# A change to a kernel

A Trainium2 kernel in raw Bass. Each change is traced through the code before it is run; then its result is given, and at the end why.

## The inputs

From the reference program:

~~~python
kernel_name = 'mk_macaron_d1_jaxref_r8_c2b3c5'
~~~

The reference program's inputs, by name, type and shape:

~~~text
L0_attn_x: float32 [16, 256, 128]
L0_attn_Wq: float32 [128, 128]
L0_attn_bq: float32 [128]
L0_attn_Wk: float32 [128, 128]
L0_attn_bk: float32 [128]
L0_attn_Wv: float32 [128, 128]
L0_attn_bv: float32 [128]
L0_attn_Wo: float32 [128, 128]
L0_attn_bo: float32 [128]
L0_ffn_w1_w: float32 [512, 128]
L0_ffn_w1_s: float32 [512]
L0_ffn_w2_w: float32 [512, 128]
L0_ffn_w2_s: float32 [512]
L0_ffn_h1_w: float32 [512, 512]
L0_ffn_h1_s: float32 [512]
L0_ffn_h2_w: float32 [512, 512]
L0_ffn_h2_s: float32 [512]
L0_ffn_w3_w: float32 [128, 512]
L0_ffn_w3_s: float32 [128]
~~~

## The kernel

This version passes the check below. Parts that the changes do not touch are left out, as marked.

~~~python
from contextlib import ExitStack
import concourse.bass as bass
from concourse import mybir
F32 = mybir.dt.float32
F32R = mybir.dt.float32r
I32 = mybir.dt.int32
ALU = mybir.AluOpType
ACT = mybir.ActivationFunctionType
AX = mybir.AxisListType
P = 128
BANKS = 8
TOK = 512
TT = TOK // P
HT = 4
# ... lines 15 to 17 left out
NEWTON = 3
HEADS, HD = 16, 8
LANES, DEEP = 4, 4
RING = 4
# ... lines 22 to 35 stand in the diff
CREDIT = 2
W_CHUNKS = 11
C_W1, C_W2, C_H1, C_H2, C_W3 = 0, 1, 2, 6, 10
W_GROUPS = ((0, 1), (1, 2), (2, 3), (3, 5), (5, 7), (7, 9), (9, 11))
W_RAW = 3
def macaron_kernel(nc, x, w_ffn, w_att, s12, sg, s3, bqk, bv, bo, eye, sel, low_rows, out):
    NT = x.shape[0] // P
    NB = NT // TT
    NP = NB // 2
    NBATCH = x.shape[0] // SEQ
    NPAIR = NBATCH // 2
# ... lines 47 to 50 left out
    with ctx:
        def sb(name, shape, dt=F32, c=ctx):
            return c.enter_context(nc.sbuf_tensor(name, shape, dt))
        def sem(name):
            return ctx.enter_context(nc.semaphore(name))
        bank = [ctx.enter_context(nc.psum_tensor(f"bank{i}", [P, 512], F32)) for i in range(BANKS)]
        X = sb("X", [P, NT, P])
        WH = sb("WH", [P, W_CHUNKS, 512], F32R)
        WL = sb("WL", [P, W_CHUNKS, 512], F32R)
        WA = sb("WA", [P, 4, P])
        S12 = sb("S12", [P, 2, HT])
        SG = sb("SG", [P, 2, HT])
# ... lines 63 to 65 left out
        BV = sb("BV", [P, TT, P])
        BO = sb("BO", [P, P])
        EYE = sb("EYE", [P, P])
# ... lines 69 to 77 left out
        half = sb("half", [P, 8], I32)
# ... lines 79 to 82 left out
        xn = sb("xn", [P, 8, P])
# ... lines 84 to 86 left out
        x_hi = sb("x_hi", [P, 2, TOK], F32R, ffn)
        x_lo = sb("x_lo", [P, 2, TOK], F32R, ffn)
# ... lines 89 to 97 left out
        for n in (1, 2):
            act_hi[n] = sb(f"act{n}_hi", [P, 2, HT, TOK], F32R, ffn)
            act_lo[n] = sb(f"act{n}_lo", [P, 2, HT, TOK], F32R, ffn)
        yT = sb("yT", [P, 2, TOK], F32, ffn)
# ... lines 102 to 118 stand in the diff
        x_rest_in = sem("x_rest_in")
        eye_in = sem("eye_in")
        att_in = sem("att_in")
        w_in = [sem(f"w_in{k}") for k in range(len(W_GROUPS))]
# ... lines 123 to 140 left out
        xhi_done = sem("xhi_done")
# ... lines 142 to 148 left out
        hid_mm = sem("hid_mm")
        g_hi = sem("g_hi")
        g_lo = sem("g_lo")
        out_mm = sem("out_mm")
# ... lines 153 to 160 left out
        k_mm = sem("k_mm")
        v_mm = sem("v_mm")
        q_hi = sem("q_hi")
        q_lo = sem("q_lo")
# ... lines 165 to 170 stand in the diff
        max_done = sem("max_done")
        max_twice = sem("max_twice")
        max_cleared = sem("max_cleared")
        m_T = sem("m_T")
        m_hi = sem("m_hi")
        m_lo = sem("m_lo")
        b_mm = sem("b_mm")
        exp_done = sem("exp_done")
        pv_mm = sem("pv_mm")
        o_out = sem("o_out")
        o_tok = sem("o_tok")
        sums_inv = sem("sums_inv")
        o_norm = sem("o_norm")
        on_T = sem("on_T")
        on_T_sb = sem("on_T_sb")
        y_mm = sem("y_mm")
        att_added = sem("att_added")
# ... lines 188 to 192 left out
        XN1 = NB + NPAIR
        L1_TILES = HT * 2
        HID_TILES = HT * 4
        block = ctx.enter_context(nc.Block())
        def wait(eng, s, v):
            if not isinstance(v, int) or v > 0:
                eng.wait_ge(s, v)
# ... lines 200 to 210 left out
        def in_step(u, prev, own=True):
            at = [(0, u - SKEW)] if own else []
            if prev:
                at.append((1, u - SKEW + UNITS))
            return [(d, v) for d, v in at if 0 <= v < UNITS + 3]
        def q_of(ring):
# ... lines 217 to 222 stand in the diff
        def _(sp):
            def weights(k):
                a, b = W_GROUPS[k]
                sp.dma_start(raw_of(k), w_ffn[:, a:b, :]).then_inc(w_in[k], 16)
# ... lines 227 to 231 left out
            sp.dma_start(EYE[:, :], eye).then_inc(eye_in, 16)
            weights(2)
            for dst, src in ((S12[:, :, :], s12), (SG[:, :, :], sg), (S3[:, :], s3)):
                sp.dma_start(dst, src).then_inc(consts_in, 16)
# ... lines 236 to 238 left out
            for dst, src in ((BQK[:, :], bqk), (BO[:, :], bo.partition_broadcast(P)), (WA[:, :, :], w_att),
                             (xT[:, :].rearrange("p (j k) -> p j k", j=DEEP), sel), (LOW_ROWS[:, :], low_rows)):
                sp.dma_start(dst, src).then_inc(att_in, 16)
            for t in range(TT):
                sp.dma_start(BV[:, t, :], bv.partition_broadcast(P)).then_inc(att_in, 16)
# ... lines 244 to 252 left out
            def load_qk(ring):
                par, t0 = ring // 2, SEQ * (ring % 2)
# ... lines 255 to 258 left out
            sp.wait_ge(h_lo, NB * HT)
            load_qk(0)
            sp.wait_ge(hid_mm, NP * HID_TILES - L2_LAST)
# ... lines 262 to 265 left out
            def next_pair(i, par):
                write_qk(i + 2, par)
                for bb in range(2):
                    sp.wait_ge(b_mm, 2 * UNITS * i + UNITS * (bb + 1))
# ... lines 270 to 275 left out
            with sp.Fori(0, NP) as i:
                sp.wait_ge(x_added, NB + 2 * i + 2 + CREDIT)
                sp.dma_start(out_t[:, bass.ds(8 * i, 8), :], X[:, bass.ds(8 * i, 8), :]).then_inc(stored, 16)
            sp.wait_ge(stored, 16 * NP)
        @block.gpsimd
        def _(pool):
# ... lines 282 to 285 left out
            def rsqrt_steps(n, base, width=8):
# ... lines 287 to 289 left out
                for it in range(NEWTON):
                    last = it == NEWTON - 1
                    for step in range(4):
                        if step == 0:
                            ins = pool.tensor_tensor(a, y, y, op=ALU.mult)
                        elif step == 1:
                            ins = pool.tensor_tensor(a, a, v, op=ALU.mult)
                        elif step == 2:
                            ins = pool.tensor_tensor(a, a, C15[:, 0:width], op=ALU.add)
                        else:
                            ins = pool.tensor_tensor(y, y, a, op=ALU.mult)
                        if last and step == 3:
                            ins.then_inc(rstd_done, 1)
                        else:
                            k += 1
                            ins.then_inc(newton_step, 1)
                            pool.wait_ge(newton_step, base + k)
            K = 4 * NEWTON - 1
            def norms(first, last, width):
                with pool.Fori(first, last) as n:
                    rsqrt_steps(n, K * n, width)
            rsqrt_steps(0, 0)
            for k in range(2, len(W_GROUPS)):
                pool.wait_ge(w_hi, k + 1)
                pool.tensor_tensor(part_of(WL, k), raw_of(k), part_of(WH, k).bitcast(F32), op=ALU.subtract)\
# ... lines 315 to 320 stand in the diff
                pool.tensor_tensor(xs, xs, BO[:, :].unsqueeze(1).broadcast_to([P, 2, P]), op=ALU.add)\
                    .then_inc(bias_added, 1)
            def max_again(b, bb):
                for qt in range(2):
                    pool.wait_ge(max_done, UNITS * b + 8 * qt + 8)
                    by_lane = neg_max[:, bb, qt, :].rearrange("p (i r) -> p i r", i=LANES)
                    top = by_lane[:, :, 0:DEEP]
                    pool.tensor_tensor(by_lane[:, :, HEADS:HEADS + DEEP], top, by_lane[:, :, DEEP:2 * DEEP], op=ALU.add)\
# ... lines 329 to 352 left out
            norms(NORMS1 + 1, NORMS1 + NP, 8)
        @block.scalar
        def _(act):
            A = nc.scalar
            A.sem_inc(g_hi, CREDIT)
            A.sem_inc(exp_done, CREDIT)
# ... lines 359 to 367 stand in the diff
            def layer1(n0, between={}):
                for t in range(L1_TILES):
                    act.wait_ge(gate_mm, n0 + t + 1)
                    wait(act, h_lo, n0 + t - SLOTS + 1)
                    A.activation(silu[:, t % SLOTS, :], bank[GATE_BANKS[t]][:, :], ACT.Silu,
                                 scale=S12[:, 0, t % HT:t % HT + 1]).then_inc(silu_done, 1)
# ... lines 374 to 377 left out
            def hidden(n0, layer, j, between={}):
                for t in range(HT):
                    n = n0 + t
                    act.wait_ge(hid_mm, n + 1)
                    act.wait_ge(g_lo, n + 1)
                    A.activation(full[:, t, :], bank[4 + t % 2][:, :], ACT.Gelu,
                                 scale=SG[:, layer, t:t + 1])
                    A.activation(act_hi[1 + layer][:, j, t, :], bank[4 + t % 2][:, :], ACT.Gelu,
                                 scale=SG[:, layer, t:t + 1]).then_inc(g_hi, 1)
                    if t in between:
                        between[t]()
            def output(n, j):
                act.wait_ge(out_mm, n + 1)
                A.activation(yT[:, j, :], bank[6 + j][:, :], ACT.Copy, scale=S3H[:, 0:1]).then_inc(y_scaled, 1)
            def x_to_sbuf(q, of=6):
                act.wait_ge(a_xT, q + 1)
                A.activation(xT[:, :], bank[of][:, :], ACT.Copy).then_inc(a_xT_sb, 1)
            def high_q(q, of=7):
                act.wait_ge(q_mm, q + 1)
                wait(act, qk_written, WRITES * q)
                A.activation(qk[:, 0, :], bank[of][:, :], ACT.Identity, bias=BQK[:, 0:1]).then_inc(q_hi, 1)
            def high_k(q, of=6):
                act.wait_ge(k_mm, q + 1)
                A.activation(qk[:, 2, :], bank[of][:, :], ACT.Identity, bias=BQK[:, 1:2]).then_inc(k_hi, 1)
            def ffn_phase(f):
                t1, t2, nb = f * NB * HT, f * NP * HID_TILES, f * NB
                def body(i, first=False, more=True):
                    g = t2 + HID_TILES * i
                    into_att = f == 0 and not more
# ... lines 407 to 445 left out
                else:
                    layer1(t1, {3: lambda: o_to_sbuf(NBATCH - 1)})
                body(0, first=True)
                with act.Fori(1, NP - 1) as i:
                    body(i)
                body(NP - 1, more=False)
            ffn_phase(0)
# ... lines 453 to 495 stand in the diff
                att_body(2 * n)
                att_body(2 * n + 1)
            att_body(NPAIR - 2, ahead=False)
            att_body(NPAIR - 1, ahead=False)
            attend(NBATCH, own=False, steps=SKEW + 3)
            ffn_phase(1)
        @block.vector
        def _(dve):
            D = nc.vector
            D.sem_inc(g_lo, SLOTS)
            D.sem_inc(x_added, CREDIT)
# ... lines 507 to 522 left out
            def take_flag():
                dve.wait_ge(flag_sum, 1)
                D.tensor_copy(flag[:, :], bank[6][0:1, 0:1]).then_inc(flag_set, 1)
            def norm_steps(n, tile0, width=8, biased=0):
                def s_stats():
                    if biased:
                        dve.wait_ge(bias_added, biased)
                    for t in range(width):
                        ins = D.bn_stats(stats[:, t, :], X[:, bass.ds(tile0 + t, 1), :])
                    ins.then_inc(stats_done, 1)
                def s_moments():
                    dve.wait_ge(stats_done, n + 1)
                    D.memset(scrap[:, 0:1], 0.0)
                    for t in range(width):
                        ins = D.bn_aggr(moments[:, t, :], stats[:, t, :])
                    ins.then_inc(moments_done, 1)
# ... lines 539 to 547 left out
                def s_guess():
                    dve.wait_ge(half_done, n + 1)
                    D.tensor_scalar(rstd[:, 0:width].bitcast(I32), half[:, 0:width], -1.0,
                                    float(RSQRT_MAGIC), ALU.mult, ALU.add).then_inc(guess_done, 1)
                return [s_stats, s_moments, s_var, s_half, s_guess]
            def normalise(n, tile0, t0, width=4):
                dve.wait_ge(rstd_done, n + 1)
                for t in range(t0, t0 + width):
# ... lines 556 to 564 stand in the diff
                D.tensor_tensor(act_lo[0][:, t // HT, t % HT, :], silu[:, t % SLOTS, :],
                                act_hi[0][:, t // HT, t % HT, :].bitcast(F32), op=ALU.subtract)\
                    .then_inc(h_lo, 1)
            def layer1(n0, between={}):
                for t in range(L1_TILES):
                    dve.wait_ge(silu_done, n0 + t + 1)
                    dve.wait_ge(up_mm, n0 + t + 1)
                    D.scalar_tensor_tensor(out=silu[:, t % SLOTS, :], in0=bank[UP_BANKS[t]][:, :],
                                           scalar=S12[:, 1, t % HT:t % HT + 1], in1=silu[:, t % SLOTS, :],
                                           op0=ALU.mult, op1=ALU.mult).then_inc(h_full, 1)
# ... lines 575 to 578 left out
            def hidden(n0, layer, j, between=()):
                for t in range(HT):
                    dve.wait_ge(g_hi, n0 + t + 1 + CREDIT)
# ... lines 582 to 586 left out
            def residual(n, tile0, j):
                dve.wait_ge(y_back, n + 1)
                xs = X[:, bass.ds(tile0, TT), :]
                D.tensor_tensor(xs, bank[6 + j][:, :].rearrange("p (t d) -> p t d", t=TT), xs, op=ALU.add)\
                    .then_inc(x_added, 1)
            def low_qk(q, c, of=None):
                hi, lo, b = ((q_hi, q_lo, 7), (k_hi, k_lo, 6))[c // 2]
                b = of or b
                dve.wait_ge(hi, q + 1)
                D.scalar_tensor_tensor(out=qk[:, c + 1, :], in0=bank[b][:, :],
# ... lines 597 to 616 stand in the diff
                n0 = 32 * lane + 2 * jj
                D.tensor_reduce(neg_max[:, bb, qt, n0:n0 + 2],
                                bank[banks[u]][:, :].rearrange("p (h k) -> p h k", h=2), axis=AX.X,
                                op=ALU.max, negate=True).then_inc(max_done, 1)
            def split_max(b, bb):
# ... lines 622 to 644 stand in the diff
                def body(i, first=False, more=True, before_last=False):
# ... lines 646 to 653 stand in the diff
                    def first_step():
                        product_lo(t1 + L1_TILES * i, L1_TILES - 1)
                        for step in steps[1:2]:
# ... lines 657 to 660 left out
                    hidden(g, 0, 0, [first_step] + steps[2:])
                    hidden(g + HT, 0, 1, [lambda: None, lambda: low_qk(0, 0, 1), lambda: low_qk(0, 2, 2)]
# ... lines 663 to 698 left out
                if f == 0:
# ... lines 700 to 711 left out
                    D.tensor_scalar(S3H[:, :], S3[:, :], 0.5, None, ALU.mult).then_inc(s3_half, 1)
# ... lines 713 to 715 left out
                    dve.wait_ge(x_rest_in, 16 * (NP - 1))
# ... lines 717 to 721 left out
                body(0, first=True)
                with dve.Fori(1, NP - 2 if f == 0 else NP - 1) as i:
                    body(i)
                if f == 0:
                    body(NP - 2, before_last=True)
                body(NP - 1, more=False)
            ffn_phase(0)
            def attend(b, bb, prev=True, prev2=True, more=True, steps=(), norm=None, ahead=None, v_pair=None):
                for u in range(UNITS):
# ... lines 731 to 750 stand in the diff
                    if u == TOKENS and prev:
                        norm_o(b - 1)
                    if u == TOKENS + 1 and prev:
                        scale_o(b - 1)
            def att_body(i, par, ahead=True, more=True, first=False):
                if ahead:
                    q = i + 2
                    steps, norm = norm_steps(norm_of(q), 4 * q, 4), (norm_of(q), 4 * q, 4)
                elif not more:
# ... lines 760 to 768 stand in the diff
                att_body(2 * n, 0)
                att_body(2 * n + 1, 1)
            att_body(NPAIR - 2, 0, ahead=False)
# ... lines 772 to 778 stand in the diff
            T = nc.tensor
            T.sem_inc(pv_mm, CREDIT)
            MM = T.matmul
            def split_mm(dst, w, xs, general):
                todo = [(wh, part) for (wh, _), (xh, xl) in zip(w, xs) for part in (xh, xl)]
                if general:
                    todo += [(wl, part) for (_, wl), (xh, xl) in zip(w, xs) for part in (xh, xl)]
                for k, (a, b) in enumerate(todo):
                    ins = MM(dst, a, b, start=k == 0, stop=k == len(todo) - 1)
# ... lines 788 to 790 left out
            def layer1(n0, nblk, general, between={}):
                for t in range(L1_TILES):
# ... lines 793 to 795 left out
                    xs = [(x_hi[:, j, :], x_lo[:, j, :])]
                    last = n - 3 if t >= 3 else n - 2
                    if t != 2:
                        wait(pe, silu_done, last + 1)
                    split_mm(bank[GATE_BANKS[t]][:, :], [w_of(C_W1, t % HT)], xs, general).then_inc(gate_mm, 1)
                    if t != 2:
                        wait(pe, h_full, last + 1)
                    split_mm(bank[UP_BANKS[t]][:, :], [w_of(C_W2, t % HT)], xs, general).then_inc(up_mm, 1)
# ... lines 804 to 807 left out
            def hidden(n0, layer, j, ready_sem, ready, general, between={}):
                pe.wait_ge(ready_sem, ready)
                xs = inputs_of(layer, j)
                c0 = (C_H1, C_H2)[layer]
                for t in range(HT):
                    pe.wait_ge(g_hi, n0 + t + 1)
                    split_mm(bank[4 + t % 2][:, :], [w_of(c0 + k, t) for k in range(HT)], xs, general)\
                        .then_inc(hid_mm, 1)
                    if t in between:
                        between[t]()
            def output(nblk, j, g_ready, general):
# ... lines 819 to 828 stand in the diff
                for t in range(TT):
                    ins = T.transpose(bank[6 + j][:, P * t:P * t + P], yT[:, j, P * t:P * t + P], EYE[:, :])
                ins.then_inc(y_back, 1)
            def transpose_att(q, t0, to=6):
                pe.wait_ge(xn_done, NB + q + 1)
                for t in range(TT):
                    ins = T.transpose(bank[to][:, P * t:P * t + P], xn[:, t0 + t, :], EYE[:, :])
                ins.then_inc(a_xT, 1)
            def project_q(q, to=7):
                pe.wait_ge(a_xT_sb, q + 1)
                MM(bank[to][:, :], WA[:, 0, :], xT[:, :], start=True, stop=True).then_inc(q_mm, 1)
            def project_k(q, to=6):
                pe.wait_ge(a_xT_sb, q + 1)
                MM(bank[to][:, :], WA[:, 1, :], xT[:, :], start=True, stop=True).then_inc(k_mm, 1)
            def project_v(q, to=7):
                for t in range(TT):
                    ins = MM(bank[to][:, P * t:P * t + P], xT[:, P * t:P * t + P], WA[:, 2, :],
                             start=True, stop=True)
                ins.then_inc(v_mm, 1)
            def max_scores(b, par, bb, u, banks=A_BANKS):
                qt, jj, lane = a_unit(u)
                rows = slice(32 * lane, 32 * lane + 32)
                ahead = next(d for d in range(1, UNITS) if banks[u - d] == banks[u])
                wait(pe, max_done, UNITS * b + u - ahead + 1)
                for i in range(2):
                    ins = MM(bank[banks[u]][:, SEQ * i:SEQ * i + SEQ],
                             q_of(2 * par + bb)[rows, 2 * jj + i, P * qt:P * qt + P],
                             k_of(2 * par + bb)[rows, 2 * jj + i, :], start=True, stop=True)
                ins.then_inc(a_mm, 1)
# ... lines 858 to 880 stand in the diff
                pe.wait_ge(max_twice, 2 * b + 2)
                for qt in range(2):
                    ins = T.transpose(bank[6][:, P * qt:P * qt + P],
# ... lines 884 to 904 stand in the diff
                t1, t2, nb, nx = f * NB * HT, f * NP * HID_TILES, f * NB, f * XN1
                def body(i, first=False, more=True):
                    g = t2 + HID_TILES * i
                    hl = t1 + L1_TILES * i
                    into_att = f == 0 and not more
                    def tokens():
                        pe.wait_ge(h_full, hl + L1_TILES)
                        transpose_att(0, 0, 0)
                    def entry(*us):
                        for u in us:
# ... lines 915 to 921 stand in the diff
                    hidden(g, 0, 0, h_lo, hl + HT, general, {2: tokens} if into_att else {})
                    back = {} if first else {0: lambda: transpose_y(before, 0),
                                             1: lambda: transpose_y(before + 1, 1)}
                    def entry_q():
                        if not first:
                            transpose_y(before, 0)
                        project_q(0, 1)
                    def entry_k():
                        if not first:
# ... lines 931 to 935 left out
                    if more:
                        for j in range(2):
                            pe.wait_ge(x_added, nb + 2 * i - 1 + j + CREDIT)
# ... lines 939 to 942 left out
                    if more:
                        def output_a():
                            output(nb + 2 * i, 0, g + 3 * HT, general)
                            pe.wait_ge(g_hi, g + 4 * HT + CREDIT)
# ... lines 947 to 950 left out
                    else:
                        pe.wait_ge(x_added, nb + 2 * i + CREDIT)
                        output(nb + 2 * i, 0, g + 3 * HT, general)
                        if into_att:
                            pe.wait_ge(g_hi, NP * HID_TILES + CREDIT)
# ... lines 956 to 968 left out
                if f == 1:
                    b = NBATCH - 1
                    def tokens():
                        pe.wait_ge(xlo_done, NB + 2)
                        tokens_of_o(b)
                    layer1(t1, nb, general, {1: tokens, 3: lambda: transpose_o(b), 4: lambda: project_out(b)})
                    pe.wait_ge(att_added, NBATCH)
# ... lines 976 to 1000 left out
            def attend(b, pair, par, bb, prev=True, prev2=True, own=True, more=True, steps=UNITS,
                       ahead=None, v_pair=None):
                npar, nbb = (par, 1) if bb == 0 else (1 - par, 0)
                ppar, pbb = (par, 0) if bb == 1 else (1 - par, 1)
                if more:
                    of = pair + 1 - nbb
                    pe.wait_ge(qk_loaded[2 * npar + nbb], LOADS // 2 * (of - npar) + LOADS)
                for u in range(steps):
                    if more:
                        max_scores(b + 1, npar, nbb, u)
                    for d, v in in_step(u, prev, own):
                        at = (b - d, par, bb) if d == 0 else (b - d, ppar, pbb)
                        if d == 0 and v == 0:
                            pe.wait_ge(m_lo, b + 1)
                        if v < UNITS:
                            scores(*at, v)
                        if v >= 4 and v % 4 == 0:
# ... lines 1018 to 1058 stand in the diff
                att_body(2 * n, 0)
                att_body(2 * n + 1, 1)
            att_body(NPAIR - 2, 0, ahead=False)
            att_body(NPAIR - 1, 1, ahead=False, more=False)
            attend(NBATCH, NPAIR, 0, 0, own=False, more=False, steps=SKEW + 3)
            ffn_phase(1, low_weights)
def kernel(**inputs):
# ... lines 1066 to 1070 left out
    def columns(v):
        return v.reshape(-1, P).T
    def k_major(w):
        return w.T.reshape(-1, P, w.shape[0]).transpose(1, 0, 2)
# ... lines 1075 to 1080 stand in the diff
    ffn = [k_major(g[n]).reshape(P, -1, 512) for n in ("ffn_w1_w", "ffn_w2_w", "ffn_h1_w", "ffn_h2_w", "ffn_w3_w")]
    arrays = {
# ... lines 1083 to 1089 stand in the diff
        "bqk": np.stack([by_lane(g["attn_bq"]), by_lane(g["attn_bk"])], axis=1),
        "bv": g["attn_bv"],
        "bo": g["attn_bo"],
        "eye": np.eye(P, dtype=np.float32),
        "sel": sel,
        "low_rows": (row // HEADS % 2).astype(np.float32)[:, None],
# ... lines 1096 to 1103 left out
~~~

## The check

Each version is built for the chip and then run in the instruction-level simulator with its race detector on. The run must end, and the outputs must be finite and agree with the reference within bounds. A version can fail by a data race, a semaphore race, a deadlock, NaN or inf, wrong values, a read of memory that it has not written, or a refusal by the build. The simulator fills memory that was never written with NaN and refuses most reads of bytes that still belong to an earlier tile. The race detector takes semaphore waits and drains, with what follows from them, as order. Queue order serves between TensorE's matmuls and transposes, except in the row-tile case below; on another engine it does not order a compute instruction's write after an earlier compute instruction's read, whatever the distance. It also counts as data races, when nothing orders them, two engines on one PSUM bank and 32-partition quadrant, reads included; two matmuls from different row tiles of one tiling mode into one bank and quadrant; and two Pool instructions in which different Q7 cores both read or both write the same 16 partitions, the cores being counted from each operand's start partition. A wait on an engine's compute instruction covers its earlier compute instructions. Most reads of SBUF or PSUM bytes last written under another tensor's name are refused, padding included.

## Change 1, to the kernel above

~~~diff
--- before.py
+++ after.py
@@ -22,14 +22,17 @@
 SEQ = 256
 SCALE = HD ** -0.5
 VW = HD + 1
-VROW = 168
+GROUPS_OF_FOUR = HEADS // 4
+STEP_G, STEP_H = 137, 32
+VROW = GROUPS_OF_FOUR * STEP_G
 UNITS = 16
 GROUPS = 4
 SKEW = 4
-TOKENS = 12
+TOKENS = 14
 GATE_BANKS = (0, 1, 4, 0, 1, 4, 0, 1)
 UP_BANKS = (2, 3, 5, 2, 3, 5, 2, 3)
 A_BANKS = (0, 1, 5) * 4 + (0, 1, 5, 1)
+B_BANKS = (2, 3, 7) * 4 + (2, 3, 7, 3)
 ENTRY_BANKS = (0, 3, 1, 2) * 4
 PARTS_OF = ((0, 0, 1, 1), (0, 1, 0, 1))
 LOADS, WRITES = 16, 16 * 8
@@ -102,17 +105,18 @@
         ffn.close()
         att = ExitStack()
         qk = sb("qk", [P, 4, 2 * SEQ], F32R, att)
-        V = [sb(f"V{i}", [P, TT, VROW], F32, att) for i in range(2)]
-        below_ring = sb("below_ring", [P, 2240], F32, att)
+        V = [sb("V0", [P, TT, VROW], F32, att)]
+        below_ring = sb("below_ring", [P, 1392], F32, att)
         QK = sb("QK", [P, RING, 2, DEEP, SEQ], F32R, att)
         m_top = sb("m_top", [P, SEQ], F32R, att)
         m_parts = sb("m_parts", [P, 2, SEQ], F32R, att)
         after_silu = sb("after_silu", [P, 1760], F32, att)
         probs = sb("probs", [P, 8, 2 * SEQ], F32, att)
-        oT = sb("oT", [P, 4, SEQ], F32, att)
-        o_sum = sb("o_sum", [P, 2, HEADS], F32, att)
+        oT = sb("oT", [P, 2, SEQ], F32, att)
+        o_sum = sb("o_sum", [P, 2, 4, 4], F32, att)
         o_nat = sb("o_nat", [P, 2, P], F32, att)
         onT = sb("onT", [P, SEQ], F32, att)
+        V.append(sb("V1", [P, TT, VROW], F32, att))
         att.close()
         consts_in = sem("consts_in")
         x_in = sem("x_in")
@@ -165,6 +169,8 @@
         k_hi = sem("k_hi")
         k_lo = sem("k_lo")
         v_set = sem("v_set")
+        v_cleared = sem("v_cleared")
+        v_ready = sem("v_ready")
         qk_written = sem("qk_written")
         qk_loaded = [sem(f"qk_loaded{r}") for r in range(RING)]
         a_mm = sem("a_mm")
@@ -217,6 +223,9 @@
             return QK[:, RING - 1 - ring, 0, :, :]
         def k_of(ring):
             return QK[:, RING - 1 - ring, 1, :, :]
+        def v_block(v):
+            return v.rearrange("p (g r) -> p g r", r=STEP_G)[:, :, 0:4 * STEP_H]\
+                .rearrange("p g (h c) -> p g h c", c=STEP_H)
         def norm_of(q):
             return NP + q - 1
         @block.sync
@@ -315,6 +324,16 @@
                     .then_inc(w_lo_rest, 1)
             norms(1, NP + 1, 8)
             pool.wait_ge(rstd_done, NP + 1)
+            def clear_v(par):
+                pool.memset(V[par][:, :, :], 0.0).then_inc(v_cleared, 1)
+                pool.wait_ge(v_cleared, par + 1)
+                for t in range(TT):
+                    ins = pool.memset(v_block(V[par][:, t, :])[:, :, :, HD:VW], 1.0)
+                ins.then_inc(v_ready, 1)
+            pool.wait_ge(hid_mm, NP * HID_TILES - 3 * HT)
+            clear_v(0)
+            pool.wait_ge(out_mm, NB)
+            clear_v(1)
             def add_bias(b):
                 pool.wait_ge(att_added, b + 1)
                 xs = X[:, bass.ds(2 * b, 2), :]
@@ -359,9 +378,9 @@
             def weight_hi(k):
                 act.wait_ge(w_in[k], 16)
                 A.activation(part_of(WH, k), raw_of(k), ACT.Copy).then_inc(w_hi, 1)
-            def split_x(n, j):
+            def split_x(n, j, of=None):
                 act.wait_ge(xT_done, n + 1)
-                A.activation(x_hi[:, j, :], bank[6 + j][:, :], ACT.Copy).then_inc(xhi_done, 1)
+                A.activation(x_hi[:, j, :], bank[of or 6 + j][:, :], ACT.Copy).then_inc(xhi_done, 1)
             def product_hi(n0, t):
                 act.wait_ge(h_full, n0 + t + 1)
                 A.activation(act_hi[0][:, t // HT, t % HT, :], silu[:, t % SLOTS, :], ACT.Copy).then_inc(h_hi, 1)
@@ -453,43 +472,41 @@
             def exp_unit(b, v):
                 act.wait_ge(b_mm, UNITS * b + v + 1)
                 act.wait_ge(pv_mm, GROUPS * b + v // 4 - 2 + 1 + CREDIT)
-                A.activation(probs[:, v % 8, :], bank[2 + v % 2][:, :], ACT.Exp, scale=SCALE)\
+                A.activation(probs[:, v % 8, :], bank[B_BANKS[v]][:, :], ACT.Exp, scale=SCALE)\
                     .then_inc(exp_done, 1)
-            def evacuate_o(b, half):
-                act.wait_ge(pv_mm, GROUPS * b + 2 * half + 2 + CREDIT)
-                A.activation(oT[:, 2 * half:2 * half + 2, :], bank[4][:, :], ACT.Copy).then_inc(o_out, 1)
+            def evacuate_o(b):
+                act.wait_ge(pv_mm, GROUPS * b + GROUPS + CREDIT)
+                A.activation(oT[:, :, :], bank[4][:, :], ACT.Copy).then_inc(o_out, 1)
             def top_max(b):
                 act.wait_ge(m_T, b + 1)
                 A.activation(m_top[:, :], bank[6][:, 0:SEQ], ACT.Copy, scale=LOW_ROWS[:, 0:1]).then_inc(m_hi, 1)
             def o_to_sbuf(b):
                 act.wait_ge(on_T, b + 1)
                 A.activation(onT[:, :], bank[6][:, 0:SEQ], ACT.Copy).then_inc(on_T_sb, 1)
-            def attend(b, prev=True, own=True, steps=UNITS, ahead=None):
+            def attend(b, prev=True, prev2=True, own=True, steps=UNITS, ahead=None):
                 for u in range(steps):
                     for d, v in in_step(u, prev, own):
                         if v < UNITS:
                             exp_unit(b - d, v)
-                        if v == 10:
-                            evacuate_o(b - d, 0)
                         if v == UNITS + 2:
-                            evacuate_o(b - d, 1)
+                            evacuate_o(b - d)
                     if u == 1 and own:
                         top_max(b)
-                    if u == 5 and ahead is not None:
+                    if u == 4 and prev2:
+                        o_to_sbuf(b - 2)
+                    if u == 7 and ahead is not None:
                         x_to_sbuf(ahead)
-                    if u == 7 and ahead is not None:
-                        high_q(ahead)
                     if u == 8 and ahead is not None:
-                        high_k(ahead)
-                    if u == 15 and own and prev:
-                        o_to_sbuf(b - 1)
+                        high_q(ahead, 6)
+                    if u == 10 and ahead is not None:
+                        high_k(ahead, 6)
                     if u == 5 and not own:
                         act.wait_ge(qk_written, WRITES * NPAIR)
                         split_x(NB, 0)
-                        split_x(NB + 1, 1)
+                        split_x(NB + 1, 1, 5)
             def att_body(i, ahead=True, first=False):
-                attend(2 * i, prev=not first)
-                attend(2 * i + 1, ahead=i + 2 if ahead else None)
+                attend(2 * i, prev=not first, prev2=not first)
+                attend(2 * i + 1, prev2=not first, ahead=i + 2 if ahead else None)
             att_body(0, first=True)
             att_body(1)
             with act.Fori(1, NPAIR // 2 - 1) as n:
@@ -556,9 +573,9 @@
                     ins = D.tensor_scalar(xn[:, t:t + 1, :], X[:, bass.ds(tile0 + t - t0, 1), :],
                                           moments[:, t, 0:1], rstd[:, t:t + 1], ALU.subtract, ALU.mult)
                 ins.then_inc(xn_done, 1)
-            def low_x(n, j):
+            def low_x(n, j, of=None):
                 dve.wait_ge(xhi_done, n + 1)
-                D.tensor_tensor(x_lo[:, j, :], bank[6 + j][:, :], x_hi[:, j, :].bitcast(F32), op=ALU.subtract)\
+                D.tensor_tensor(x_lo[:, j, :], bank[of or 6 + j][:, :], x_hi[:, j, :].bitcast(F32), op=ALU.subtract)\
                     .then_inc(xlo_done, 1)
             def product_lo(n0, t):
                 dve.wait_ge(h_hi, n0 + t + 1)
@@ -597,20 +614,14 @@
                                        scalar=BQK[:, c // 2:c // 2 + 1], in1=qk[:, c, :].bitcast(F32),
                                        op0=ALU.add, op1=ALU.subtract).then_inc(lo, 1)
             def set_v(q, par, of=7):
+                dve.wait_ge(v_ready, par + 1)
                 dve.wait_ge(v_mm, q + 1)
                 for t in range(TT):
                     ins = D.tensor_tensor(
-                        V[par][:, t, 0:HEADS * VW].rearrange("p (h v) -> p h v", v=VW)[:, :, 0:HD],
-                        bank[of][:, P * t:P * t + P].rearrange("p (h v) -> p h v", v=HD),
-                        BV[:, t, :].rearrange("p (h v) -> p h v", v=HD), op=ALU.add)
+                        v_block(V[par][:, t, :])[:, :, :, 0:HD],
+                        bank[of][:, P * t:P * t + P].rearrange("p (g h v) -> p g h v", h=4, v=HD),
+                        BV[:, t, :].rearrange("p (g h v) -> p g h v", h=4, v=HD), op=ALU.add)
                 ins.then_inc(v_set, 1)
-            def clear_v():
-                for par in range(2):
-                    D.memset(V[par][:, :, :], 0.0).then_inc(v_set, 1)
-                dve.wait_ge(v_set, 2)
-                for par in range(2):
-                    ones_of = V[par][:, :, 0:HEADS * VW].rearrange("p t (h v) -> p t h v", v=VW)
-                    D.memset(ones_of[:, :, :, HD:VW], 1.0).then_inc(v_set, 1)
             def max_unit(b, bb, u, banks=A_BANKS):
                 dve.wait_ge(a_mm, UNITS * b + u + 1)
                 qt, jj, lane = a_unit(u)
@@ -622,23 +633,28 @@
                 dve.wait_ge(m_hi, b + 1)
                 D.tensor_tensor(m_parts[:, bb, :], bank[6][:, 0:SEQ], m_top[:, :].bitcast(F32),
                                 op=ALU.subtract).then_inc(m_lo, 1)
-            def o_of(qt):
-                return bank[6 + qt][:, :].rearrange("p (h v) -> p h v", v=32)
+            def o_of(r):
+                return bank[6][:, :].rearrange("p (q r h c) -> p q r h c", q=2, r=2, c=STEP_H)[:, :, r, :, :]
+            def o_rows(s0, s1):
+                return o_nat[:, :, :].rearrange("p q (h s v) -> p q h s v", h=4, v=HD)[:, :, :, s0:s1, :]
             def norm_o(b):
+                dve.wait_ge(o_tok, b + 1)
+                packed = o_of(0)[:, :, :, 0:3 * VW].rearrange("p q h (s v) -> p q h s v", v=VW)
+                D.reciprocal(o_sum[:, :, :, 0:3], packed[:, :, :, :, HD])
+                D.reciprocal(o_sum[:, :, :, 3], o_of(1)[:, :, :, HD]).then_inc(sums_inv, 1)
+            def scale_o(b):
+                dve.wait_ge(sums_inv, b + 1)
+                packed = o_of(0)[:, :, :, 0:3 * VW].rearrange("p q h (s v) -> p q h s v", v=VW)
                 for qt in range(2):
-                    dve.wait_ge(o_tok, 2 * b + qt + 1)
-                    D.reciprocal(o_sum[:, qt, :], o_of(qt)[:, :, HD]).then_inc(sums_inv, 1)
-            def scale_o(b):
-                for qt in range(2):
-                    dve.wait_ge(sums_inv, 2 * b + qt + 1)
-                    D.tensor_tensor(o_nat[:, qt, :].rearrange("p (h v) -> p h v", v=HD),
-                                    o_of(qt)[:, :, 0:HD],
-                                    o_sum[:, qt, :].unsqueeze(2).broadcast_to([P, HEADS, HD]),
-                                    op=ALU.mult).then_inc(o_norm, 1)
+                    D.tensor_tensor(o_rows(0, 3)[:, qt, :, :, :], packed[:, qt, :, :, 0:HD],
+                                    o_sum[:, qt, :, 0:3].unsqueeze(3).broadcast_to([P, 4, 3, HD]), op=ALU.mult)
+                D.tensor_tensor(o_rows(3, 4)[:, :, :, 0, :], o_of(1)[:, :, :, 0:HD],
+                                o_sum[:, :, :, 3].unsqueeze(3).broadcast_to([P, 2, 4, HD]), op=ALU.mult)\
+                    .then_inc(o_norm, 1)
             def add_att(b, tile0):
                 dve.wait_ge(y_mm, b + 1)
                 xs = X[:, bass.ds(tile0, 2), :]
-                D.tensor_tensor(xs, bank[7][:, 0:SEQ].rearrange("p (t d) -> p t d", t=2), xs, op=ALU.add)\
+                D.tensor_tensor(xs, bank[6][:, 0:SEQ].rearrange("p (t d) -> p t d", t=2), xs, op=ALU.add)\
                     .then_inc(att_added, 1)
             def ffn_phase(f):
                 t1, t2, nb, n0 = f * NB * HT, f * NP * HID_TILES, f * NB, f * NORMS1
@@ -646,8 +662,6 @@
                     g = t2 + HID_TILES * i
                     into_att = f == 0 and not more
                     n, tile0 = n0 + i + 1, 8 * i + 8
-                    if into_att:
-                        clear_v()
                     steps = norm_steps(n, tile0) if more else []
                     for step in steps[0:1]:
                         step()
@@ -731,20 +745,20 @@
                     if more:
                         max_unit(b + 1, 1 - bb, u)
                     if u == 2:
-                        if prev2:
-                            add_att(b - 2, 2 * b - 4)
                         split_max(b, bb)
+                    if u == 5 and prev2:
+                        add_att(b - 2, 2 * b - 4)
                     if u == 3 and norm is not None:
                         n, tile0, width = norm
                         normalise(n, tile0, 0)
                         if width > 4:
                             normalise(n, tile0 + 4, 4)
-                    if u == 5 and v_pair is not None:
-                        set_v(*v_pair)
+                    if u == 9 and v_pair is not None:
+                        set_v(*v_pair, 6)
                     if u == 8 and ahead is not None:
-                        low_qk(ahead, 0)
-                    if u == 9 and ahead is not None:
-                        low_qk(ahead, 2)
+                        low_qk(ahead, 0, 6)
+                    if u == 11 and ahead is not None:
+                        low_qk(ahead, 2, 6)
                     if u >= 7:
                         for step in steps[u - 7:u - 6]:
                             step()
@@ -760,9 +774,9 @@
                     steps, norm = norm_steps(NORMS1, 0, biased=4), (NORMS1, 0, 8)
                 else:
                     steps, norm = (), None
-                attend(2 * i, 0, prev=not first, prev2=not first, steps=steps)
-                attend(2 * i + 1, 1, prev2=not first, more=more, norm=norm, ahead=i + 2 if ahead else None,
+                attend(2 * i, 0, prev=not first, prev2=not first, steps=steps,
                        v_pair=(i + 1, 1 - par) if more else None)
+                attend(2 * i + 1, 1, prev2=not first, more=more, norm=norm, ahead=i + 2 if ahead else None)
             att_body(0, 0, first=True)
             att_body(1, 1)
             with dve.Fori(1, NPAIR // 2 - 1) as n:
@@ -772,7 +786,7 @@
             att_body(NPAIR - 1, 1, ahead=False, more=False)
             add_att(NBATCH - 2, 2 * NBATCH - 4)
             low_x(NB, 0)
-            low_x(NB + 1, 1)
+            low_x(NB + 1, 1, 5)
             ffn_phase(1)
         @block.tensor
         def _(pe):
@@ -819,10 +833,10 @@
                 pe.wait_ge(g_lo, g_ready + SLOTS)
                 split_mm(bank[6 + j][:, :], [w_of(C_W3, k) for k in range(HT)], inputs_of(2, j), general)\
                     .then_inc(out_mm, 1)
-            def transpose_x(nx, j):
+            def transpose_x(nx, j, to=None):
                 pe.wait_ge(xn_done, nx + 1)
                 for t in range(TT):
-                    ins = T.transpose(bank[6 + j][:, P * t:P * t + P], xn[:, 4 * j + t, :], EYE[:, :])
+                    ins = T.transpose(bank[to or 6 + j][:, P * t:P * t + P], xn[:, 4 * j + t, :], EYE[:, :])
                 ins.then_inc(xT_done, 1)
             def transpose_y(nblk, j):
                 pe.wait_ge(y_scaled, nblk + 1)
@@ -858,23 +872,24 @@
             def scores(b, par, bb, v):
                 jj, kt, lane = b_unit(v)
                 rows = slice(32 * lane, 32 * lane + 32)
-                pe.wait_ge(exp_done, UNITS * b + v - 1 + CREDIT)
+                last = next(d for d in range(1, UNITS) if B_BANKS[v - d] == B_BANKS[v])
+                wait(pe, exp_done, UNITS * b + v - last + 1 + CREDIT)
                 for i in range(2):
-                    dst = bank[2 + v % 2][:, SEQ * i:SEQ * i + SEQ]
+                    dst = bank[B_BANKS[v]][:, SEQ * i:SEQ * i + SEQ]
                     MM(dst, k_of(2 * par + bb)[rows, 2 * jj + i, P * kt:P * kt + P],
                        q_of(2 * par + bb)[rows, 2 * jj + i, :], start=True, stop=False)
                     ins = MM(dst, SEL[rows, 2 * jj + i, :], m_parts[rows, bb, :], start=False, stop=True)
                 ins.then_inc(b_mm, 1)
             def weigh(b, par, bb, g, kt):
                 pe.wait_ge(exp_done, UNITS * b + 4 * g + 2 * kt + 2 + CREDIT)
-                if kt == 0 and g % 2 == 0:
-                    wait(pe, o_out, 2 * b + g // 2)
+                if kt == 0 and g == 0:
+                    wait(pe, o_out, b)
                 for h in range(4):
-                    col = VW * (4 * g + h)
-                    ins = MM(bank[4][32 * h:32 * h + 32, SEQ * (g % 2):SEQ * (g % 2) + SEQ],
+                    col = STEP_H * h + (4 * STEP_H * g if g < 3 else STEP_G * g)
+                    ins = MM(bank[4][32 * h:32 * h + 32, SEQ * (g // 3):SEQ * (g // 3) + SEQ],
                              V[par][:, 2 * bb + kt, col:col + 32],
                              probs[:, (4 * g + 2 * kt + h % 2) % 8, SEQ * (h // 2):SEQ * (h // 2) + SEQ],
-                             start=kt == 0, stop=kt == 1, tile_position=(0, 32 * h))
+                             start=kt == 0 and g in (0, 3), stop=kt == 1 and g >= 2, tile_position=(0, 32 * h))
                 if kt == 1:
                     ins.then_inc(pv_mm, 1)
             def max_rows(b, bb):
@@ -884,21 +899,21 @@
                                       neg_max[:, bb, qt, :], EYE[:, :])
                 ins.then_inc(m_T, 1)
             def tokens_of_o(b):
-                pe.wait_ge(o_out, 2 * b + 2)
+                pe.wait_ge(o_out, b + 1)
                 for qt in range(2):
-                    for g in range(4):
-                        ins = T.transpose(bank[6 + qt][:, P * g:P * g + P], oT[:, g, P * qt:P * qt + P],
-                                          EYE[:, :])
-                    ins.then_inc(o_tok, 1)
+                    for r in range(2):
+                        ins = T.transpose(bank[6][:, SEQ * qt + P * r:SEQ * qt + P * r + P],
+                                          oT[:, r, P * qt:P * qt + P], EYE[:, :])
+                ins.then_inc(o_tok, 1)
             def transpose_o(b):
-                pe.wait_ge(o_norm, 2 * b + 2)
+                pe.wait_ge(o_norm, b + 1)
                 for qt in range(2):
                     ins = T.transpose(bank[6][:, P * qt:P * qt + P], o_nat[:, qt, :], EYE[:, :])
                 ins.then_inc(on_T, 1)
             def project_out(b):
                 pe.wait_ge(on_T_sb, b + 1)
                 for qt in range(2):
-                    dst = bank[7][:, P * qt:P * qt + P]
+                    dst = bank[6][:, P * qt:P * qt + P]
                     ins = MM(dst, onT[:, P * qt:P * qt + P], WA[:, 3, :], start=True, stop=True)
                 ins.then_inc(y_mm, 1)
             def ffn_bodies(f, general):
@@ -915,7 +930,7 @@
                             if u == 0:
                                 pe.wait_ge(qk_loaded[0], LOADS)
                             if u == 1:
-                                pe.wait_ge(v_set, 4 + 1)
+                                pe.wait_ge(v_set, 1)
                             max_scores(0, 0, 0, u, ENTRY_BANKS)
                     pe.wait_ge(h_full, hl + 6)
                     before = nb + 2 * i - 2
@@ -1018,41 +1033,51 @@
                             weigh(*at, v // 4 - 1, 0)
                         if v >= 6 and v % 4 == 2:
                             weigh(*at, v // 4 - 1, 1)
-                    if u == 1 and prev2:
+                    if u == 1 and own:
+                        if prev2:
+                            pe.wait_ge(o_norm, b - 1)
+                        elif prev:
+                            pe.wait_ge(v_set, pair + 2)
+                        max_rows(b, bb)
+                    if u == 4 and prev2:
+                        if own:
+                            pe.wait_ge(m_lo, b + 1)
+                        else:
+                            pe.wait_ge(o_norm, b - 1)
+                        transpose_o(b - 2)
+                    if u == 5 and prev2:
                         project_out(b - 2)
-                    if u == 1 and own:
-                        if not prev2:
-                            pe.wait_ge(m_lo, b) if prev else pe.wait_ge(k_lo, 2)
-                        max_rows(b, bb)
-                    if u == 5 and not own:
+                    if u == steps - 1 and not own:
                         pe.wait_ge(att_added, b - 1)
                         transpose_x(XN1, 0)
-                        transpose_x(XN1 + 1, 1)
-                    if u == 4 and v_pair is not None:
-                        pe.wait_ge(att_added, b - 1) if prev2 else pe.wait_ge(q_lo, 2)
-                        project_v(v_pair)
-                    if u == 5 and ahead is not None:
+                        transpose_x(XN1 + 1, 1, 5)
+                    if u == 9 and v_pair is not None:
+                        if prev2:
+                            pe.wait_ge(att_added, b - 1)
                         pe.wait_ge(m_lo, b + 1)
-                        transpose_att(ahead, 0)
+                        project_v(v_pair, 6)
                     if u == 7 and ahead is not None:
-                        pe.wait_ge(v_set, 4 + v_pair + 1)
-                        project_q(ahead)
+                        if prev2:
+                            pe.wait_ge(att_added, b - 1)
+                        pe.wait_ge(m_lo, b + 1)
+                        pe.wait_ge(v_set, pair + 2)
+                        transpose_att(ahead, 0, 6)
                     if u == 8 and ahead is not None:
-                        project_k(ahead)
+                        project_q(ahead, 6)
+                    if u == 10 and ahead is not None:
+                        pe.wait_ge(q_lo, ahead + 1)
+                        project_k(ahead, 6)
                     if u == TOKENS and own and prev:
                         if ahead is not None:
                             pe.wait_ge(k_lo, ahead + 1)
-                        else:
-                            pe.wait_ge(m_lo, b + 1)
-                            if v_pair is not None:
-                                pe.wait_ge(v_set, 4 + v_pair + 1)
+                        elif v_pair is not None:
+                            pe.wait_ge(v_set, v_pair + 1)
+                        elif prev2:
+                            pe.wait_ge(att_added, b - 1)
                         tokens_of_o(b - 1)
-                    if u == 15 and own and prev:
-                        transpose_o(b - 1)
             def att_body(i, par, ahead=True, more=True, first=False):
-                attend(2 * i, i, par, 0, prev=not first, prev2=not first)
-                attend(2 * i + 1, i, par, 1, prev2=not first, more=more, ahead=i + 2 if ahead else None,
-                       v_pair=i + 1 if more else None)
+                attend(2 * i, i, par, 0, prev=not first, prev2=not first, v_pair=i + 1 if more else None)
+                attend(2 * i + 1, i, par, 1, prev2=not first, more=more, ahead=i + 2 if ahead else None)
             att_body(0, 0, first=True)
             att_body(1, 1)
             with pe.Fori(1, NPAIR // 2 - 1) as n:
@@ -1075,6 +1100,8 @@
     def by_lane(v):
         v = v.reshape(*v.shape[:-1], 2, 2, 2, 2, HD)
         return np.moveaxis(v, (-4, -2, -1, -5, -3), (-5, -4, -3, -2, -1)).reshape(*v.shape[:-5], P)
+    def packed_rows(w):
+        return w.reshape(4, 4, HD, -1).transpose(1, 0, 2, 3).reshape(P, -1)
     row = np.arange(P)
     sel = np.zeros((P, DEEP, P), np.float32)
     sel[row[row % HEADS < DEEP], row[row % HEADS < DEEP] % HEADS, :] = 1.0
@@ -1083,7 +1110,7 @@
         "x": x.reshape(-1, P),
         "w_ffn": np.concatenate(ffn, axis=1),
         "w_att": np.stack([by_lane(g["attn_" + n].T) for n in ("Wq", "Wk")]
-                          + [g["attn_" + n].T for n in ("Wv", "Wo")], axis=1),
+                          + [g["attn_Wv"].T, packed_rows(g["attn_Wo"].T)], axis=1),
         "s12": np.stack([columns(g["ffn_w1_s"]), columns(g["ffn_w2_s"])], axis=1),
         "sg": np.stack([columns(g["ffn_h1_s"]), columns(g["ffn_h2_s"])], axis=1),
         "s3": columns(g["ffn_w3_s"]),
~~~

### Trace

1. Hunks in order.
- Constants: `VROW` 168 → 4·137 = 548; `TOKENS` 14; `B_BANKS` over banks 2, 3, 7.
- SBUF: `V0` grows and `below_ring` shrinks to 1392; `oT` is [P,2,256]; `V1` moves to the end.
- New semaphores `v_cleared`, `v_ready`; new view `v_block`.
- Pool takes over `clear_v`, gated by `hid_mm` and `out_mm`.
- ACT: Exp reads `B_BANKS[v]`; one `evacuate_o` per batch; new step numbers; bank 6 for q and k; bank 5 for `split_x(NB + 1)`.
- DVE: `set_v` through `v_block`; packed `norm_o` and `scale_o`; `add_att` from bank 6; `v_pair` moves to the even batch.
- PE: `scores` and `weigh` re-indexed; all side jobs on bank 6; waits rewritten.
- Host: `packed_rows` on Wo.

2. Does the ring move? Before: 2·4·168 + 2240 = 3584 floats below `QK`. After: 4·548 + 1392 = 3584. `QK`, `m_top` and `probs` keep their addresses. Past `probs`, `oT` loses 512 floats and `V1` adds 2192, a net 6720 bytes. The FFN allocation lines are left out, so no total can be formed.

3. `V0` covers bytes 8192 to 16960 of the shared region, after the 8 KiB `qk`. In printed order `x_hi` and `x_lo` take the first 8 KiB; the next FFN tensors are left out. The clear waits `hid_mm >= NP*16 - 12`, which follows `h_lo >= hl + HT` on PE. With the `h_full >= hl + L1_TILES` wait in `tokens`, which PE passes before the last of these tiles, it covers `product_lo` tiles 0 to 5 of the last body but not tiles 6 and 7, which read `silu`. Whether `V0` overlaps a live `silu` slot depends on the lines left out. `V1` waits `out_mm >= NB`, the last phase-0 `output` matmul, which comes after every read of `act_hi` and `act_lo`.

4. Pool pairs in `clear_v`: the zero memset increments `v_cleared`, and the wait precedes the ones memsets. All operands start at partition 0 with 128 partitions, so each core keeps its own 16. `set_v` waits `v_ready >= par + 1`, giving 1 for V0 and 2 for V1, each value from one increment. `weigh` for pair p follows a PE wait on `v_set`: 1 at entry, then `pair + 2` at u=1 or u=7 of the odd batch, or `v_pair + 1` at u=14.

5. Packing. `v_block` puts head (g,h) at 137g + 32h, with the one at +8. For g<3, `col` = 32h + 128g, so the values sit at window offset 9g (0, 9, 18, last column 26 < 32). Can another head intrude? For g=1, group 0's last head ends at column 104, below 128, and head (1,h−1) ends at 137+32h−24, below the window start 128+32h. For g=2, head (1,3) ends at 241 < 256. For g=3, `col` = 411+32h, and the last window ends at 539 ≤ 548. The remaining columns hold zeros.

6. Accumulation in bank 4. The order is g0kt0 (start), g0kt1, g1, g2, then g3kt0 (start, columns 256 to 511). The Trainium skill, "PSUM — Partial Sum Buffer", states that a first matmul clears the written-bits of the whole bank on its quadrants and leaves the data. g3's start comes after g2kt1 in program order, so columns 0 to 255 are complete and are only read afterwards. Each h has its own quadrant. `evacuate_o` waits `pv_mm >= 4b + 4 + 2`, and the next g0 waits `o_out >= b`.

7. Output order. After the transposes, bank 6 holds (qt, r, h, c). `o_nat` column 32h + 8s + v holds head 4s + h. `packed_rows` reshapes Wo.T as (g,h,v) and swaps to (h,g,v), giving row 32h+8g+v. These match. `packed[:, :, :, :, HD]` has three free dims, and each op has one PSUM input.

8. `B_BANKS` reuse. v=0 (bank 2): index −4 gives 2, so last=4 and the wait is 16b−3+2, the Exp of unit 16b−4. v=1: last=2. v=2: last=4. v=15: last=2. For b=0 the values are −1, 2, 1 for v=0, 1, 2 (v=1: 1−2+1+2 = 2; v=2: 2−4+1+2 = 1). Both positive values are below or at the preset credit of 2 and order nothing.

9. First use of bank 7 by `scores(0, v=2)` at u=6. The earlier users are phase-0 `residual` on DVE (bank 6+j) and possibly the entry projections. PE waits `m_lo >= 1` at v=0 and `max_done` in `max_scores`. Both are DVE increments issued after `ffn_phase(0)`, and a wait covers the engine's earlier instructions. ACT's phase-0 reads precede `top_max(0)`, which `m_lo` follows.

10. Bank 6 chain for an even batch b≥2:
- `max_rows` waits `o_norm >= b−1`, that is `scale_o(b−2)` at u=15 of batch b−1.
- `top_max` precedes `split_max` through `m_hi`.
- `transpose_o` waits `m_lo`; `project_out` waits `on_T_sb`; `add_att` waits `y_mm`.
- With a `v_pair`, `project_v` waits `att_added >= b−1` and `tokens_of_o` waits `v_set`; in the last pair, which has none, `tokens_of_o` waits `att_added`.

Odd batch: `transpose_att` waits `att_added`; `project_q` waits `a_xT_sb`; `project_k` waits `q_lo`; `tokens_of_o` waits `k_lo`. Without `ahead` it waits `att_added`.

11. First trips. The diff removes `pe.wait_ge(k_lo, 2)` before `max_rows(0)`. For b=0, `prev` and `prev2` are false, so no wait stands at u=1 itself. Earlier in the same step `max_scores(1, u=1)` waits `max_done >= 16+1−ahead+1`. `A_BANKS[1]` = 1 and index −1 is 1, so ahead=2 and the wait is 16, the last entry `max_unit`. At u=0 PE waits `qk_loaded[1]`. `max_rows` waits `max_twice >= 2`, which follows `max_done >= 16`. Whether `low_qk(1, 2)` reads bank 6 and precedes that DVE unit is in lines left out. For b=1, `v_set >= 2` covers `set_v(1)` on bank 6.

12. `xT` hazard. `project_v(i+1)` at batch 2i reads `xT` of pair i+1, written at batch 2i−1 (the entry writes pair 1). The overwrite `x_to_sbuf(i+2)` follows `a_xT`, which is issued after `project_v` on PE. Does `V[1−par]` still have readers at u=9? Its last `weigh` is at v=18, u=6, for batch 2i−1. `set_v` waits `v_mm`, from a later PE instruction. `oT` is rewritten after `pv_mm` of batch b at u=6 of b+1, later on PE than `tokens_of_o(b−1)` at u=14. `o_sum` and `o_nat` rewrites follow `o_tok`, which comes after PE's `o_norm` wait.

13. Cycles. DVE `add_att` at u=5 needs PE u=5, which needs ACT u=4, which needs PE u=4 and `m_lo` from DVE u=2. `low_qk(…, 2)` at u=11 needs ACT u=10, which needs PE u=10 and `q_lo` from DVE u=8. Every dependence in these two chains points to an earlier or equal step.

14. Tail. PE u=1 has `own` false. At u=4 it waits `o_norm >= NBATCH−1`, then runs `project_out`. At u=6 it waits `att_added`, then writes banks 6 and 5. Bank 5's last reader is `max_unit` of the last batch, before `add_att` on DVE. ACT blocks at u=5 in `split_x` until `xT_done`. PE's `weigh` at u=6 needs `exp_done` through unit 15, which ACT runs at u=3, so no cycle forms. In phase 1 `tokens` waits `xlo_done >= NB + 2`, covering bank 6. Gate t=2 writes bank 4 after `o_out`, through `tokens_of_o` at t=1. Bank 5 at t=2 is covered the same way. `att_added >= NBATCH` follows.

15. Weighing. No fault follows from the printed lines. The riskiest new access is `tokens_of_o` and its neighbours sharing bank 6, closed by the `v_set`, `k_lo` and `att_added` waits at `u == TOKENS`. Two points rest on lines left out: the overlap of the Pool clears with FFN tensors, and the removed `k_lo` wait. Either would show as a data race. The forecast is a pass.

Verdict before the run: it passes the check (chance of passing: 62 in 100).

### Result

The version passed the check. It also gave the right result on a Trainium2 chip.

## Why change 1 passed

A near version failed with a data race:

~~~text
PsumBankConflict: PSUM bank conflict (core 0): Activation READ(bank4) and the earlier PE WRITE(bank4) both use PSUM bank 4, partitions 0-31, and nothing orders them: the earlier instruction is PE instruction #988 and engine Activation is only synchronized with PE instructions through #981.
Prior Instruction I-6776 :  PE Matmult wait:S[exp_done]>=16 out=[dt.float32@bank4_set+256:[[512, 32], [1, 256]]] in=[dt.float32@probs_set+2048:[[4096, 128], [1, 256]], dt.float32@V0_set+411:[[2192, 128], [1, 32]]] start_tensor_calc=True stop_tensor_calc=False tile_size=(128, 32) tile_position=(0, 0) 
[cut]
~~~

From that version to this one (the hunks that bear on the fault; 11 others are left out):

~~~diff
--- before.py
+++ after.py
@@ -475,7 +475,7 @@
                 A.activation(probs[:, v % 8, :], bank[B_BANKS[v]][:, :], ACT.Exp, scale=SCALE)\
                     .then_inc(exp_done, 1)
-            def evacuate_o(b, half):
-                act.wait_ge(pv_mm, GROUPS * b + half + 3 + CREDIT)
-                A.activation(oT[:, half, :], bank[4][:, SEQ * half:SEQ * half + SEQ], ACT.Copy).then_inc(o_out, 1)
+            def evacuate_o(b):
+                act.wait_ge(pv_mm, GROUPS * b + GROUPS + CREDIT)
+                A.activation(oT[:, :, :], bank[4][:, :], ACT.Copy).then_inc(o_out, 1)
             def top_max(b):
                 act.wait_ge(m_T, b + 1)
@@ -483,17 +483,17 @@
             def o_to_sbuf(b):
                 act.wait_ge(on_T, b + 1)
-                A.activation(onT[:, :], bank[6][:, SEQ:2 * SEQ], ACT.Copy).then_inc(on_T_sb, 1)
-            def attend(b, prev=True, own=True, steps=UNITS, ahead=None):
+                A.activation(onT[:, :], bank[6][:, 0:SEQ], ACT.Copy).then_inc(on_T_sb, 1)
+            def attend(b, prev=True, prev2=True, own=True, steps=UNITS, ahead=None):
                 for u in range(steps):
                     for d, v in in_step(u, prev, own):
                         if v < UNITS:
                             exp_unit(b - d, v)
-                        if v == UNITS - 1:
-                            evacuate_o(b - d, 0)
                         if v == UNITS + 2:
-                            evacuate_o(b - d, 1)
+                            evacuate_o(b - d)
                     if u == 1 and own:
                         top_max(b)
-                    if u == 6 and ahead is not None:
+                    if u == 4 and prev2:
+                        o_to_sbuf(b - 2)
+                    if u == 7 and ahead is not None:
                         x_to_sbuf(ahead)
                     if u == 8 and ahead is not None:
@@ -886,7 +884,5 @@
                 pe.wait_ge(exp_done, UNITS * b + 4 * g + 2 * kt + 2 + CREDIT)
                 if kt == 0 and g == 0:
-                    wait(pe, o_out, 2 * b - 1)
-                if kt == 0 and g == 3:
-                    wait(pe, o_out, 2 * b)
+                    wait(pe, o_out, b)
                 for h in range(4):
                     col = STEP_H * h + (4 * STEP_H * g if g < 3 else STEP_G * g)
~~~

The weak spot is bank 4, where PE writes and ACT reads. `weigh` packs groups 0 to 2 into columns 0:256 and group 3 into 256:512. The deciding rule comes from the message and from the Trainium skill, "PSUM — Partial Sum Buffer", which agree: two engines on one bank and quadrant collide even on disjoint columns.

The near version copied half 0 at `v == UNITS - 1`, after `pv_mm >= GROUPS * b + half + 3 + CREDIT`, which is 5 for b=0 and covers groups 0 to 2 only. Group 3 waited `o_out >= 2 * b`, which covers only the previous batch and is skipped at b=0. The matmul I-6776 is `weigh` with b=0, g=3, kt=0, h=0: `exp_done` 12+2+2 = 16, V0 offset 137·3 = 411, probs slot 4 at 2048, output at +256. The ACT instruction is cut from the message; it is likely `evacuate_o(0, 0)`. The near version on the chip: not run.

The same matmul stands in the passing version. There one copy runs at `v == UNITS + 2` behind `act.wait_ge(pv_mm, GROUPS * b + GROUPS + CREDIT)`, 6 for b=0, which follows the last matmul of group 3. In the other direction, `wait(pe, o_out, b)` holds the next batch's group 0 until that copy has ended.

The trace in hindsight. No step that bears on the outcome was found false. Two are loose: step 1's "all side jobs on bank 6" passes over `transpose_x(XN1 + 1, 1, 5)`, which writes bank 5, and step 14 passes over `transpose_o`, which PE runs at u=4, with `project_out` only at u=5. Step 6 decided it: it quoted both bank 4 waits, `pv_mm >= 4b + 4 + 2` and `o_out >= b`, though it argued mainly about written-bits and did not state the bank-collision rule those waits satisfy. Step 15 ranked bank 6 as riskiest; the near version's run broke on bank 4.

Steps 2, 3 and 11 rested on left-out lines, as did step 9's "possibly the entry projections". The pass settles them for this run: the space fits, and neither the Pool clears of `V0` and `V1` nor the removed `k_lo` wait drew a race report.

To carry over. When several matmul groups are packed into column ranges of one PSUM bank, check that the evacuating engine's wait counts every group that writes that bank and quadrant and does not itself wait for that evacuation, not only the columns it reads, and that the next writer waits for that evacuation.
